# A change to a kernel

A Trainium2 kernel in raw Bass. Each change is traced through the code before it is run; then its result is given, and at the end why.

## The inputs

From the reference program:

~~~python
kernel_name = 'mk_vit_tower_d2_tok_img512_r4_8483b6'
~~~

The reference program's inputs, by name, type and shape:

~~~text
x: float32 [64, 3, 224, 224]
L0_tok_w: float32 [128, 768]
L0_tok_b: float32 [128]
L0_attn_Wq: float32 [128, 128]
L0_attn_Wk: float32 [128, 128]
L0_attn_Wv: float32 [128, 128]
L0_ffn_Wr: float32 [128, 8]
L0_ffn_W1: float32 [8, 128, 512]
L0_ffn_b1: float32 [8, 512]
L0_ffn_W2: float32 [8, 512, 128]
L0_ffn_b2: float32 [8, 128]
L1_attn_Wq: float32 [128, 128]
L1_attn_Wk: float32 [128, 128]
L1_attn_Wv: float32 [128, 128]
L1_attn_Wo: float32 [128, 128]
L1_attn_bo: float32 [128]
L1_attn_q_gamma: float32 [16]
L1_attn_q_beta: float32 [16]
L1_attn_k_gamma: float32 [16]
L1_attn_k_beta: float32 [16]
L1_ffn_Wg: float32 [128, 8]
L1_ffn_bg: float32 [8]
L1_ffn_W1: float32 [8, 128, 512]
L1_ffn_b1: float32 [8, 512]
L1_ffn_W2: float32 [8, 512, 128]
L1_ffn_b2: float32 [8, 128]
~~~

## The kernel

This version passes the check below. Parts that the changes do not touch are left out, as marked.

~~~python
from contextlib import ExitStack
import concourse.bass as bass
from concourse import mybir
ALU = mybir.AluOpType
ACT = mybir.ActivationFunctionType
F32 = mybir.dt.float32
BF16 = mybir.dt.bfloat16
X = mybir.AxisListType.X
IMAGES, CHANNELS, SIDE, PATCH = 64, 3, 224, 16
GRID = SIDE // PATCH
TOKENS = GRID * GRID
TILE = TOKENS // 2
D = 128
EXPERTS, FF = 8, 512
CHUNKS = FF // 128
ALL = IMAGES * TOKENS
UNITS = IMAGES // 2
TPU = 4
COLS = TPU * TILE
# ... lines 20 to 26 left out
def wait(eng, sem, value, apart=False):
    if isinstance(value, int) and value <= 0:
        return
    eng.wait_ge(sem, value)
    if apart and not isinstance(value, int):
        eng.sem_inc(PASSED[str(eng.engine)], 1)
class EarlyLoads:
    def __init__(self, done_sem):
        self.sem, self.pairs = done_sem, []
    def add(self, dst, src):
        self.pairs.append((dst, src))
    def issue(self, sp):
        for dst, src in self.pairs:
# ... lines 40 to 45 stand in the diff
    def then(self, ins):
        self.mark(ins)
        self.eng.wait_ge(self.sem, self.base + self.k)
    def later(self, ins):
# ... lines 50 to 52 left out
        self.eng.wait_ge(self.sem, at)
    def mark(self, ins):
        ins.then_inc(self.sem, 1)
        self.k += 1
        assert self.k <= self.per
# ... lines 58 to 61 left out
def software_pipeline(eng, emit, depth, unroll, count):
    head = -(-(depth + 2) // unroll) * unroll
    for n in range(head):
        emit(n, n)
    with eng.Fori(head // unroll, count // unroll) as j:
        for k in range(unroll):
            emit(j * unroll + k, k)
    for n in range(count, count + depth):
        emit(n, n)
def live(n, skew, count):
    return not isinstance(n, int) or 0 <= n - skew < count
def build(nc, x, L0_tok_w, L0_tok_b, L0_attn_Wq, L0_attn_Wk, L0_attn_Wv, L0_ffn_Wr, L0_ffn_W1, L0_ffn_b1,
          L0_ffn_W2, L0_ffn_b2, L1_attn_Wq, L1_attn_Wk, L1_attn_Wv, L1_attn_Wo, L1_attn_bo, L1_attn_q_gamma,
          L1_attn_q_beta, L1_attn_k_gamma, L1_attn_k_beta, L1_ffn_Wg, L1_ffn_bg, L1_ffn_W1, L1_ffn_b1,
          L1_ffn_W2, L1_ffn_b2, acc_dram):
    with ExitStack() as ctx:
        def sb(name, shape, dt=F32, where=ctx):
            return where.enter_context(nc.sbuf_tensor(name, shape, dt))
        def ps(name, shape, dt=F32, where=ctx):
            return where.enter_context(nc.psum_tensor(name, shape, dt))
        def sem(name):
            return ctx.enter_context(nc.semaphore(name))
        for e in (nc.scalar, nc.vector, nc.gpsimd, nc.sync):
            PASSED[str(e.engine)] = sem(f"passed_{len(PASSED)}")
        ident = sb("ident", [128, 128])
        ident_b = sb("ident_b", [128, 128], BF16)
        ones = sb("ones", [128, 128])
        mask_qk = sb("mask_qk", [TILE, TILE], BF16)
        halfpow = sb("halfpow", [128, 64])
        logits_dram = nc.dram_tensor("logits_scratch", [EXPERTS, ALL], F32, kind="Internal").ap()
        hd_dram = nc.dram_tensor("h_scratch", [ALL, D], F32, kind="Internal").ap()
        xn_dram = nc.dram_tensor("xn_scratch", [ALL, D], F32, kind="Internal").ap()
        rows_dram = nc.dram_tensor("rows_scratch", [EXPERTS * REGION + 512, ROW], F32, kind="Internal").ap()
        made = AttentionConstants(sb, sem, ident)
        groups = Groups(sb, sem, made.base[:, UNITS % 2, :], acc_dram, rows_dram)
        qk_gains = [g.rearrange("(s o) -> s o", o=1).unsqueeze(0).to_broadcast([HEADS, HD, 1])
                    for g in (L1_attn_q_gamma, L1_attn_q_beta, L1_attn_k_gamma, L1_attn_k_beta)]
        b_rows = lambda b: b.rearrange("e (f p) -> (e f) p", p=128)
        early = EarlyLoads(sem("early_in"))
# ... lines 101 to 103 left out
        b1n_topk, b1n_routed = (sb(f"b1n_{i}", [EXPERTS * CHUNKS, 128]) for i in range(2))
        wr_all = sb("wr_all", [128, EXPERTS])
        for i, w in enumerate((L1_attn_Wq, L1_attn_Wk, L1_attn_Wv, L1_attn_Wo)):
            early.add(attn_w[:, i, :], w)
        early.add(wg_sb[:], L1_ffn_Wg)
        early.add(bo_b[:], L1_attn_bo.unsqueeze(0).to_broadcast([TILE, D]))
        early.add(bg_b[:], L1_ffn_bg.unsqueeze(0).to_broadcast([TILE, EXPERTS]))
        for i, g in enumerate(qk_gains):
            early.add(gains[:, i:i + 1], g)
# ... lines 113 to 126 stand in the diff
                     mask_qk, halfpow, logits_dram, xn_dram):
    with ExitStack() as ph:
        S = lambda name, shape, dt=F32: sb(name, shape, dt, ph)
        P = lambda name, shape, dt=F32: ps(name, shape, dt, ph)
# ... lines 131 to 147 left out
        hT = S("hT", [D, 2, COLS])
# ... lines 149 to 175 left out
        p_embed = P("p_embed", [128, 512])
        p_htr = P("p_htr", [TILE, TPU, D])
        p_score = [P(f"p_score{i}", [TILE, 512]) for i in range(2)]
        p_ptr = [P(f"p_ptr{i}", [TILE, 512]) for i in range(2)]
        p_tr = P("p_tr", [128, 512])
        p_mm = P("p_mm", [128, 512])
# ... lines 182 to 201 left out
        with nc.Block() as block:
# ... lines 203 to 207 left out
            def _(pool):
                pool.memset(ones[:], 1.0).then_inc(consts_ready, 1)
                pool.memset(halfpow[:], -0.5).then_inc(consts_ready, 1)
                for t in (ident, ident_b, mask_qk):
                    pool.memset(t[:], 0.0).then_inc(cstep, 1)
                pool.wait_ge(cstep, 3)
                for t in (ident, ident_b):
# ... lines 215 to 243 left out
            def _(pe):
# ... lines 245 to 249 left out
                pe.transpose(p_tr[:, 0:128], t3[:, 2, :], ident[:]).then_inc(w_mm, 1)
                for j in range(half):
                    if j >= 2:
                        pe.wait_ge(w_copied, 2 + j - 1)
                    pe.transpose(p_score[j % 2][0:2 * rows, 0:128], w_sel[:, j, :], ident[:]).then_inc(w_mm, 1)
# ... lines 255 to 419 left out
        def image_there(eng, n, k):
            wait(eng, img_loaded[k % 2], (n // 2 + 1) * 16 * 12 if isinstance(n, int) else
                 (n - (k % 2)) * (16 * 6) + 16 * 12, apart=True)
            wait(eng, embedded, n - 1, apart=True)
        def emit_act(act):
            def emit(ahead, k_ahead):
                n, k = ahead - 1, k_ahead - 1
                if live(n, 1, UNITS):
# ... lines 428 to 430 left out
                    act.copy(hcur[:, (k - 1) % 4], p_htr[:]).then_inc(h_ready, 1)
                if live(n, 2, UNITS):
                    u = n - 2
                    wait(act, xd_turned, u + 1)
                    act.copy(xdT[:, (k - 2) % 2, :], p_tr[:, 0:COLS]).then_inc(xdT_ready, 1)
                    wait(act, u_ready, u + 1)
                    act.mul(uT[:, (k - 2) % 2, :], p_mm[:, 0:COLS], score_scale[:, 0:1]).then_inc(uT_ready, 1)
                if live(ahead, 0, UNITS):
                    image_there(act, ahead, k_ahead)
                    js = slice(0, half // 2)
                    act.copy(pix[:, k_ahead % 2, js, :], by_column(k_ahead, js)).then_inc(pix_ready, 1)
                if live(n, 4, UNITS):
                    u = n - 4
                    wait(act, xn2_turned, u + 1)
                    act.copy(xn2T[:, (k - 4) % 2, :], p_tr[:, 0:COLS]).then_inc(xn2T_ready, 1)
                if live(n, 3, UNITS):
                    u = n - 3
                    wait(act, probs_turned, u + 1)
                    for m in range(2):
                        act.copy(probsT[:, (k - 3) % 2, m, :], p_ptr[m][:, 0:CAUSAL]).then_inc(probsT_ready, 1)
                    wait(act, mixed, u + 1)
                    act.copy(mixT[:, (k - 3) % 2, :], p_mm[:, 0:COLS]).then_inc(mixT_ready, 1)
# ... lines 453 to 469 left out
                if live(n, 4, UNITS):
                    u = n - 4
                    wait(act, routed, u + 1)
                    if not isinstance(u, int) or u >= 2:
                        wait(act, lg_stored[k % 2], (u // 2) * 16 if isinstance(u, int) else (u - (k % 2)) * 8)
                    act.copy(lg[:, k % 2, :], p_mm[0:EXPERTS, 0:COLS]).then_inc(lg_ready, 1)
# ... lines 476 to 478 left out
        def emit_dve(dve):
            def emit(n, k):
# ... lines 481 to 516 left out
                if live(n, 3, UNITS):
# ... lines 518 to 523 left out
                    if not isinstance(u, int) or u >= 2:
                        wait(dve, h2_stored[s], (u // 2) * 16 if isinstance(u, int) else (u - s) * 8)
# ... lines 526 to 536 left out
                    if not isinstance(u, int) or u >= 2:
                        wait(dve, xn2_stored[s], (u // 2) * 16 if isinstance(u, int) else (u - s) * 8)
# ... lines 539 to 580 left out
def topk_experts(nc, sb, ps, sem, early, made, groups, wr_all, w1, b1n, w2, b2, hd_dram, ident, ones, logits_dram,
# ... lines 582 to 592 left out
    with ExitStack() as outer:
# ... lines 594 to 597 left out
        with ExitStack() as ph:
            S = lambda name, shape, dt=F32: sb(name, shape, dt, ph)
            P = lambda name, shape, dt=F32: ps(name, shape, dt, ph)
# ... lines 601 to 636 left out
            with nc.Block() as block:
# ... lines 638 to 670 left out
                def _(pe):
                    pe.wait_ge(v, 1)
                    pe.transpose(p_s[0][0:1, 0:128], col[:, 0:1], ident[:]).then_inc(pe_s, 1)
# ... lines 674 to 679 left out
                    pe.transpose(p_s[0][0:1, 128:256], col[:, 2:3], ident[:]).then_inc(pe_s, 1)
# ... lines 681 to 778 left out
        G = 512
        GT = G // 128
        PG = CAP // G
        GROUPS = EXPERTS * PG
        FC = FF // 128
        with ExitStack() as ph:
            S = lambda name, shape, dt=F32: sb(name, shape, dt, ph)
            P = lambda name, shape, dt=F32: ps(name, shape, dt, ph)
            w1e = S("w1e", [128, 2, FF])
            w2e = S("w2e", [128, 2, FC, D])
            b1T = S("b1T", [128, EXPERTS * FC])
            b2e = S("b2e", [128, 2, D])
# ... lines 791 to 794 left out
            xgT = S("xgT", [128, 2, G])
            hT = S("ffn_hT", [128, 2, FC, G])
            pr = S("pr", [128, 2, PG, GT])
            prs = S("prs", [128, 2, GT])
            yb = S("yb", [128, 2, GT, D])
            yw = S("yw", [128, 2, GT, D])
            p_x, p_y, p_l = P("p_x", [128, G]), P("p_y", [128, GT, D]), P("p_l", [128, 512])
            p_up = [P(f"p_up{i}", [128, G]) for i in range(2)]
            w_in = [sem(f"expert_in{i}") for i in range(2)]
            b1_turned, b1_ready = sem("b1_turned"), sem("b1_ready")
            take_ready, turned, xgT_ready = sem("take_ready"), sem("xg_turned"), sem("xgT_ready")
            g_in = [sem(f"tokens_in{i}") for i in range(2)]
            up, act_h, logit, exp_l, val = sem("up"), sem("gelu"), sem("slot_logit"), sem("slot_exp"), sem("slot_val")
            down, ybs, ywr = sem("down"), sem("y_biased"), sem("y_weighted")
            added = [sem(f"added{i}") for i in range(2)]
            DEPTH, UNROLL = 5, 4
            with nc.Block() as block:
                @block.sync
                def _(sp):
                    def emit(n, k):
                        if live(n, 0, GROUPS) and k % PG == 0:
# ... lines 816 to 818 left out
                            wait(sp, ybs, n - PG)
                            e1 = span(e, 1)
                            sp.dma_start(w1e[:, s, :], w1[e1].rearrange("e k f -> k (e f)")).then_inc(w_in[s], 16)
                            sp.dma_start(w2e[:, s], w2[e1].rearrange("e (f p) d -> p (e f) d", p=128)
                                         ).then_inc(w_in[s], 16)
                            sp.dma_start(b2e[:, s, :], b2[e1].to_broadcast([128, D])).then_inc(w_in[s], 16)
# ... lines 825 to 853 left out
                def _(pe):
                    def emit(n, k):
                        def lower(t):
                            if not live(n, 4, GROUPS):
                                return
                            u = n - 4
                            if t == 0:
                                wait(pe, act_h, (u + 1) * FC)
                                wait(pe, ybs, u)
                            for f in range(FC):
                                last = pe.matmul(p_y[:, t, :], hT[:, k % 2, f, t * 128:(t + 1) * 128],
                                                 w2e[:, ((k - 4) // PG) % 2, f, :], start=(f == 0), stop=(f == FC - 1))
                            if t == GT - 1:
                                last.then_inc(down, 1)
                        for f in range(FC):
                            if live(n, 3, GROUPS):
# ... lines 870 to 876 left out
                                wait(pe, act_h, u * FC + f - 1)
# ... lines 878 to 880 left out
                            if f == 1 and live(n, 2, GROUPS):
# ... lines 882 to 885 left out
                                wait(pe, xgT_ready, u)
# ... lines 887 to 889 left out
                            if f == 2 and live(n, 2, GROUPS):
                                u = n - 2
                                wait(pe, xgT_ready, u + 1)
# ... lines 893 to 900 left out
                    early.wait(pe)
                    pe.transpose(p_y[:, 0, 0:EXPERTS * FC], b1n[:], ident[0:EXPERTS * FC, 0:EXPERTS * FC]
                                 ).then_inc(b1_turned, 1)
                    pe.wait_ge(b1_ready, 1)
                    software_pipeline(pe, emit, DEPTH, UNROLL, GROUPS)
                @block.scalar
                def _(act):
                    act.wait_ge(b1_turned, 1)
                    act.copy(b1T[:], p_y[:, 0, 0:EXPERTS * FC]).then_inc(b1_ready, 1)
                    act.wait_ge(b1_ready, 1)
                    def emit(n, k):
                        for f in range(FC):
                            if live(n, 3, GROUPS):
# ... lines 914 to 917 left out
                                wait(act, up, u * FC + f + 1, apart=True)
                                act.activation(hT[:, (k - 3) % 2, f, :], p_up[f % 2][:], ACT.Gelu,
                                               bias=b1T[:, span(e * FC + f, 1)]).then_inc(act_h, 1)
                            if f == 1 and live(n, 2, GROUPS):
                                u = n - 2
                                wait(act, turned, u + 1)
                                wait(act, up, (u - 1) * FC)
                                wait(act, logit, u - 1)
                                act.copy(xgT[:, k % 2, :], p_x[:]).then_inc(xgT_ready, 1)
                        if live(n, 4, GROUPS):
                            u = n - 4
                            r = k % 2
                            wait(act, ybs, u + 1)
                            wait(act, val, u + 1)
                            if not isinstance(u, int) or u >= 2:
                                wait(act, added[r], (u // 2) * 16 * GT if isinstance(u, int) else (u - r) * (8 * GT))
# ... lines 934 to 945 left out
                def _(dve):
                    early.wait(dve)
                    def emit(n, k):
# ... lines 949 to 953 left out
                        if live(n, 4, GROUPS):
# ... lines 955 to 958 left out
                            if not isinstance(u, int) or u >= 4:
                                wait(dve, added[r], (u // 2 - 1) * 16 * GT if isinstance(u, int) else
                                     (u - r - 2) * (8 * GT))
                            if not isinstance(u, int):
# ... lines 963 to 970 left out
                            dve.tensor_tensor(yb[:, r], p_y[:], b2e[:, s, :].unsqueeze(1).to_broadcast([128, GT, D]),
                                              ALU.add).then_inc(ybs, 1)
# ... lines 973 to 976 left out
REGION = ALL + 512
ROW = D + 2
def done(eng, sem, per, u, at=None, units=UNITS, apart=False):
    if isinstance(u, int):
# ... lines 981 to 984 left out
    wait(eng, sem, u * per + (per if at is None else at), apart)
RSQRT_MAGIC = float(0x5F3759DF)
# ... lines 987 to 997 left out
class AttentionConstants:
    MADE = 8 + 4 + 3
    def __init__(self, sb, sem, ident):
        self.ident = ident
        self.center = sb("center", [D, D])
        self.head_of = sb("head_of", [D, HEADS])
        self.tri = sb("tri", [TILE, TILE], BF16)
        self.ones_b = sb("ones_b", [TILE, TILE], BF16)
        self.lower_e = sb("lower_e", [TILE, TPU, EXPERTS, EXPERTS])
        self.aux_l = sb("aux_l", [128, HEADS, TILE], BF16)
        self.aux_r = sb("aux_r", [128, 2, 2, 3 * TILE], BF16)
        self.vals = sb("vals", [TILE, 4, TPU, HEADS, 32])
        self.token = sb("token", [TILE, TPU])
        self.base = sb("region_fill", [TILE, 2, EXPERTS])
        self.cst, self.cfix = sem("a_const"), sem("a_const_fix")
    def make(self, pool):
        cst, cfix, base, token = self.cst, self.cfix, self.base, self.token
        center, head_of, tri, ones_b, lower_e = self.center, self.head_of, self.tri, self.ones_b, self.lower_e
        aux_l, aux_r, vals, ident = self.aux_l, self.aux_r, self.vals, self.ident
# ... lines 1017 to 1045 left out
                       [[0, 2], [1, TILE]], -1)
        pool.memset(vals[:, :, :, :, HD:HD + 1], 1.0).then_inc(cfix, 1)
        pool.tensor_scalar(center[:], center[:], -1.0 / HD, None, ALU.mult).then_inc(cfix, 1)
        sel[0] += 2
# ... lines 1050 to 1058 stand in the diff
        I32 = mybir.dt.int32
        self.fill, self.acc_dram, self.rows_dram = fill, acc_dram, rows_dram
        self.pad = sb("pad", [128, GT, ROW])
        self.zero_rows = sb("zero_rows", [128, GT, D])
        self.firsts = sb("firsts", [1, EXPERTS])
        self.steps = sb("steps", [1, PER_EXPERT])
        self.gnum = sb("gnum", [1, MOST])
        self.counts = sb("counts", [1, EXPERTS])
        self.more = sb("more", [1, EXPERTS, PER_EXPERT])
        self.ngroups = sb("ngroups", [1, EXPERTS])
        self.one8 = sb("one8", [1, EXPERTS])
# ... lines 1070 to 1076 stand in the diff
        self.row_tab = sb("row_tab", [1, MOST], I32)
        self.fill_tab = sb("fill_tab", [1, EXPERTS], I32)
        self.landed_f = sb("landed_f", [1, MOST + 2])
        self.landed_tab = sb("landed_tab", [1, MOST], I32)
        self.again = sb("same_expert_again", [1, MOST])
        self.tabs, self.cst, self.padded = sem("group_tables"), sem("r_const"), sem("padded")
    def constants(self, pool):
        G, GT, MOST, PER_EXPERT = self.G, self.GT, self.MOST, self.PER_EXPERT
# ... lines 1085 to 1089 left out
        pool.iota(self.steps[:], [[G, PER_EXPERT]], base=0, channel_multiplier=0, **kw).then_inc(self.cst, 1)
# ... lines 1091 to 1094 left out
        pool.iota(self.pad[:, :, D], [[128, GT]], base=ALL, channel_multiplier=1, **kw).then_inc(self.cst, 1)
    def tables(self, dve):
        G, GT, MOST, PER_EXPERT = self.G, self.GT, self.MOST, self.PER_EXPERT
        st = Steps(dve, self.tabs, 100, 0)
# ... lines 1099 to 1101 left out
        st.then(dve.tensor_tensor(self.more[:], self.counts[:].unsqueeze(2).to_broadcast([1, EXPERTS, PER_EXPERT]),
                                  self.steps[:].unsqueeze(1).to_broadcast([1, EXPERTS, PER_EXPERT]), ALU.is_gt))
        st.then(dve.tensor_reduce(self.ngroups[:], self.more[:], X, ALU.add))
        st.mark(dve.tensor_tensor_scan(self.gend[:], self.one8[:], self.ngroups[:], 0.0, ALU.mult, ALU.add))
# ... lines 1106 to 1122 stand in the diff
        st.then(dve.tensor_scalar(self.ge[:], self.ge[:], float(EXPERTS - 1), None, ALU.min))
        st.mark(dve.tensor_copy(self.expert_tab[:], self.ge[:]))
    def pad_regions(self, sp):
        G = self.G
        sp.wait_ge(self.tabs, 1)
        sp.wait_ge(self.cst, 8)
        for e in range(EXPERTS):
            at = sp.value_load(self.fill_tab[0:1, e:e + 1], min_val=e * REGION, max_val=e * REGION + ALL)
            sp.dma_start(self.rows_dram[bass.ds(at, G), :].rearrange("(t p) c -> p t c", p=128), self.pad[:]
                         ).then_inc(self.padded, 16)
        sp.dma_start(self.rows_dram[EXPERTS * REGION:EXPERTS * REGION + G, :].rearrange("(t p) c -> p t c", p=128),
                     self.pad[:]).then_inc(self.padded, 16)
        sp.dma_start(self.acc_dram[ALL:ALL + G, :].rearrange("(t p) c -> p t c", p=128), self.zero_rows[:]
# ... lines 1136 to 1142 stand in the diff
        U32 = mybir.dt.uint32
        center, head_of, tri, ones_b, lower_e = made.center, made.head_of, made.tri, made.ones_b, made.lower_e
        aux_l, aux_r, vals, token, base = made.aux_l, made.aux_r, made.vals, made.token, made.base
# ... lines 1146 to 1200 left out
        p_tr = P("a_p_tr", [128, 512])
        p_q = [P(f"a_p_q{i}", [128, 512]) for i in range(2)]
        p_max = [P(f"a_p_max{i}", [TILE, 512]) for i in range(2)]
        p_sc = [P(f"a_p_sc{i}", [TILE, 512]) for i in range(2)]
        p_av = P("a_p_av", [128, 512])
# ... lines 1206 to 1245 left out
        def dma_done(eng, sems, u, k, per=1):
            if isinstance(u, int):
                if u >= 0:
                    eng.wait_ge(sems[k % 2], (u // 2 + 1) * 16 * per)
            else:
                eng.wait_ge(sems[k % 2], (u - k % 2 + 2) * (8 * per))
        hd_view = hd_dram.rearrange("(t p) d -> p t d", p=TILE)
        acc_view = acc_dram[0:ALL, :].rearrange("(t p) d -> p t d", p=TILE)
        def sp_emit(sp):
            def emit(n, k):
# ... lines 1256 to 1261 stand in the diff
                    sp.dma_start(h3b[:, (k - 3) % 2], hd_view[:, span(u * TPU, TPU), :]
                                 ).then_inc(h3b_in[(k - 3) % 2], 16)
                if live(n, 4, UNITS):
# ... lines 1265 to 1268 left out
            groups.pad_regions(sp)
            for s in h4_stored:
                sp.wait_ge(s, 16 * UNITS // 2)
        def pe_emit(pe):
            def turn(dst, src):
                return pe.transpose(dst, src, ident[0:src.shape[0], 0:src.shape[0]])
            def emit(n, k):
                on = [live(n, i, UNITS) for i in range(7)]
                r1, r2, r3, r4, r5 = ((k - i) % 2 for i in range(1, 6))
                def max_bank(i):
# ... lines 1279 to 1289 left out
                    if b < 2:
                        pe.matmul(bank[:, 0:4 * TILE], qT_b[:, r2, o:o + TILE],
                                  k_head_b[:, r2, 4 * b:4 * b + 4, o:o + TILE], start=True, stop=False)
                        last = pe.matmul(bank[:, 0:4 * TILE], ident_b[0:TILE, 0:TILE],
                                         mask_qk[:].unsqueeze(1).to_broadcast([TILE, 4, TILE]),
                                         start=False, stop=True)
                    else:
# ... lines 1297 to 1299 left out
                        last = pe.matmul(bank[:, 0:2 * PAIR].rearrange("p (h c) -> p h c", h=2)[:, :, TILE:PAIR],
                                         ident_b[0:TILE, 0:TILE],
                                         mask_qk[:].unsqueeze(1).to_broadcast([TILE, 2, TILE]),
# ... lines 1303 to 1464 left out
            early.wait(pe)
            pe.wait_ge(made.cfix, made.MADE)
# ... lines 1467 to 1469 left out
            pe.transpose(p_tr[:, 3 * D:4 * D], w_nat[:, 3, :], ident[:]).then_inc(wmm, 1)
            pe.wait_ge(wcp, 3)
            software_pipeline(pe, emit, DEPTH, UNROLL, UNITS)
        def act_emit(act):
            def emit(n, k):
# ... lines 1475 to 1512 left out
                if on[4]:
                    done(act, av, 2, n - 4, 1)
                    done(act, o_turned, 2, n - 5)
                    act.copy(oT[:, 0].rearrange("p g c -> p (g c)"), p_av[:, 0:2 * PAIR]).then_inc(oT_ready, 1)
# ... lines 1517 to 1524 left out
                if on[4]:
                    done(act, av, 2, n - 4, 2)
                    act.copy(oT[:, 1].rearrange("p g c -> p (g c)"), p_av[:, 0:2 * PAIR]).then_inc(oT_ready, 1)
                if on[5]:
                    done(act, xn4_turned, 1, n - 5)
                    done(act, gated, 1, n - 7)
                    act.copy(xn4T[:, r5, :], p_q[0][:, 0:COLS]).then_inc(xn4T_ready, 1)
# ... lines 1532 to 1536 left out
                if on[5]:
                    done(act, ln4, N["ln4"], n - 5)
                    dma_done(act, scattered, n - 7, (k - 5) % 2, 2 * TPU)
                    act.copy(row[:, r5, 1, :, 0:D], row[:, r5, 0, :, 0:D]).then_inc(row2_ready, 1)
                exps(4, 7)
                if on[4]:
                    done(act, o2_turned, 1, n - 4)
                    act.copy(o2T[:, r4, :], p_tr[:, 0:COLS]).then_inc(o2T_ready, 1)
# ... lines 1545 to 1560 left out
                if on[0]:
                    done(act, xn_turned, 1, n)
                    done(act, qkv, 4, n - 2)
                    act.copy(xnT[:, k % 2, :], p_tr[:, 0:COLS]).then_inc(xnT_ready, 1)
# ... lines 1565 to 1568 left out
            early.wait(act)
# ... lines 1570 to 1580 left out
        def dve_emit(dve):
            def emit(n, k):
# ... lines 1583 to 1588 left out
                def maxes(lo, hi):
# ... lines 1590 to 1592 left out
                    for i in range(lo, hi):
# ... lines 1594 to 1597 left out
                        if b < 2:
                            dve.tensor_reduce(negmax[:, r2, 2 * m, 4 * b:4 * b + 4],
                                              p_max[i % 2][:, 0:4 * TILE].rearrange("p (h c) -> p h c", h=4),
                                              X, ALU.max, negate=True).then_inc(maxed, 1)
                        else:
                            h = 2 * (b - 2)
                            dve.tensor_reduce(negmax[:, r2, 2 * m + 1, h:h + 2],
                                              p_max[i % 2][:, 0:2 * PAIR].rearrange("p (h c) -> p h c", h=2),
                                              X, ALU.max, negate=True).then_inc(maxed, 1)
# ... lines 1607 to 1719 left out
                if on[0]:
# ... lines 1721 to 1726 left out
                    assert ln_st.k == N["a_ln"], ln_st.k
# ... lines 1728 to 1750 left out
            early.wait(dve)
            dve.wait_ge(made.cfix, made.MADE)
            dve.tensor_scalar(gains[:, 0:2], gains[:, 0:2], float(HD) ** -0.5, None, ALU.mult).then_inc(wcp, 1)
# ... lines 1754 to 1757 left out
            groups.tables(dve)
        def pool_emit(pool):
            def inverse_root(dst, tmp, src, scale, ready, at):
# ... lines 1761 to 1763 left out
                pool.tensor_tensor(dst, tmp, halfpow[0:TILE, 0:w], ALU.pow).then_inc(ready, 1)
            def emit(n, k):
                on = [live(n, i, UNITS) for i in range(7)]
                r1, r2, r3, r4, r5 = ((k - i) % 2 for i in range(1, 6))
                if on[4]:
# ... lines 1769 to 1771 left out
                    pool.tensor_tensor(h3o[:, r4], h3b[:, r4], bo_b[:].unsqueeze(1).to_broadcast([TILE, TPU, D]),
# ... lines 1773 to 1783 left out
                if on[6]:
# ... lines 1785 to 1787 left out
                    for c in range(2):
                        for t in range(TPU):
                            pool.indirect_dma_start(
                                rows_dram, bass.IndirectOffsetOnAxis(ap=slot_u[:, k % 2, c, t:t + 1], axis=0),
# ... lines 1792 to 1799 left out
        with nc.Block() as block:
# ... lines 1801 to 1809 left out
            @block.vector
            def _(dve):
                dve_emit(dve)
# ... lines 1813 to 1819 stand in the diff
    U32 = mybir.dt.uint32
    assert MOST % 4 == 0
    with ExitStack() as ph:
# ... lines 1823 to 1830 stand in the diff
        xg = S("r_xg", [128, 2, GT, ROW])
        xgT = S("r_xgT", [128, 2, G])
# ... lines 1833 to 1842 stand in the diff
        up, act_h, down, ybs, ywr = sem("r_up"), sem("silu"), sem("r_down"), sem("r_y_biased"), sem("r_y_weighted")
        added = [sem(f"r_added{i}") for i in range(2)]
        DEPTH, UNROLL = 3, 4
        def finish(eng, s, per, u, at=None, apart=False):
            done(eng, s, per, u, at, MOST, apart)
        def dma_done(eng, sems, u, k, per):
            if isinstance(u, int):
                if u >= 0:
                    eng.wait_ge(sems[k % 2], (min(u, MOST - 2 + k % 2) // 2 + 1) * 16 * per)
            else:
                eng.wait_ge(sems[k % 2], (u - k % 2 + 2) * (8 * per))
        with nc.Block() as block:
            @block.sync
            def _(sp):
                def emit(n, k):
                    if live(n, 0, MOST):
# ... lines 1859 to 1861 left out
                        finish(sp, turned, 1, n - 2)
                        finish(sp, split, 1, n - 2)
                        sp.dma_start(xg[:, s], rows_dram[bass.ds(r, G), :].rearrange("(t p) c -> p t c", p=128)
                                     ).then_inc(x_in[s], 16)
                        s = k % 4
# ... lines 1867 to 1876 stand in the diff
                def emit(n, k):
                    if live(n, 3, MOST):
                        u = n - 3
                        dma_done(pool, added, u - 2, (k - 5) % 2, GT)
                        if isinstance(u, int) and u < 3:
# ... lines 1882 to 1886 left out
                        finish(pool, ywr, 1, u, apart=True)
                        for t in range(GT):
                            pool.indirect_dma_start(acc_dram,
# ... lines 1890 to 1892 left out
                software_pipeline(pool, emit, DEPTH, UNROLL, MOST)
                for a in added:
                    pool.wait_ge(a, 16 * GT * MOST // 2)
# ... lines 1896 to 1918 stand in the diff
                    for f in range(FC):
                        if live(n, 1, MOST):
                            u = n - 1
                            if f == 0:
# ... lines 1923 to 1935 stand in the diff
                            for t in range(GT):
                                last = pe.transpose(p_x[:, t * 128:(t + 1) * 128], xg[:, k % 2, t, 0:D], ident[:])
                            last.then_inc(turned, 1)
                software_pipeline(pe, emit, DEPTH, UNROLL, MOST)
# ... lines 1940 to 1946 stand in the diff
                        u = n - 1
                        e = act.value_load(expert_tab[0:1, span(u, 1)], min_val=0, max_val=EXPERTS - 1)
                        finish(act, down, 1, u - 2)
# ... lines 1950 to 1961 stand in the diff
                        finish(act, ybs, 1, u)
                        finish(act, split, 1, u)
                        dma_done(act, added, u - 2, r, GT)
                        for t in range(GT):
                            last = act.mul(yw[:, r, t, :], yb[:, r, t, :], wt[:, (k - 2) % 4, t:t + 1])
# ... lines 1967 to 1969 left out
            def _(dve):
                def emit(n, k):
                    if live(n, 0, MOST):
                        dma_done(dve, x_in, n, k, 1)
                        dma_done(dve, added, n - 4, k, GT)
                        finish(dve, ywr, 1, n - 4)
                        dve.tensor_copy(wt[:, k % 4, :], xg[:, k % 2, :, D + 1])
                        dve.tensor_copy(idx[:, k % 4, :], xg[:, k % 2, :, D]).then_inc(split, 1)
                    if live(n, 2, MOST):
                        u = n - 2
                        r = k % 2
# ... lines 1981 to 1989 stand in the diff
_INS = ['x', 'L0_tok_w', 'L0_tok_b', 'L0_attn_Wq', 'L0_attn_Wk', 'L0_attn_Wv', 'L0_ffn_Wr', 'L0_ffn_W1',
        'L0_ffn_b1', 'L0_ffn_W2', 'L0_ffn_b2', 'L1_attn_Wq', 'L1_attn_Wk', 'L1_attn_Wv', 'L1_attn_Wo', 'L1_attn_bo',
        'L1_attn_q_gamma', 'L1_attn_q_beta', 'L1_attn_k_gamma', 'L1_attn_k_beta', 'L1_ffn_Wg', 'L1_ffn_bg',
        'L1_ffn_W1', 'L1_ffn_b1', 'L1_ffn_W2', 'L1_ffn_b2']
_OUTS = [((ALL + Groups.G, D), 'float32')]
def kernel(**inputs):
# ... lines 1996 to 2011 left out
    return got[0][:ALL].reshape(IMAGES, TOKENS, D)
~~~

## The check

Each version is built for the chip and then run in the instruction-level simulator with its race detector on. The run must end, and the outputs must be finite and agree with the reference within bounds. A version can fail by a data race, a semaphore race, a deadlock, NaN or inf, wrong values, a read of memory that it has not written, or a refusal by the build. The simulator fills memory that was never written with NaN and refuses most reads of bytes that still belong to an earlier tile.

## Change 1, to the kernel above

~~~diff
--- before.py
+++ after.py
@@ -40,6 +40,17 @@
             sp.dma_start(dst, src).then_inc(self.sem, 16)
     def wait(self, eng):
         eng.wait_ge(self.sem, 16 * len(self.pairs))
+class LowerWeights:
+    def __init__(self, sb, sem, w2, b2):
+        self.w2, self.b2 = w2, b2
+        self.w2e = sb("w2_all", [128, EXPERTS, CHUNKS, D])
+        self.b2e = sb("b2_all", [128, EXPERTS, D])
+        self.sem = sem("w2_all_in")
+    def load(self, sp, e):
+        sp.dma_start(self.w2e[:, e], self.w2[e].rearrange("(f p) d -> p f d", p=128)).then_inc(self.sem, 16)
+        sp.dma_start(self.b2e[:, e, :], self.b2[e:e + 1].to_broadcast([128, D])).then_inc(self.sem, 16)
+    def wait(self, eng):
+        eng.wait_ge(self.sem, 32 * EXPERTS)
 class Steps:
     def __init__(self, eng, sem, per, unit):
         self.eng, self.sem, self.base, self.k, self.per = eng, sem, unit * per, 0, per
@@ -113,14 +124,14 @@
         early.add(b1n_topk[:], b_rows(L0_ffn_b1))
         early.add(b1n_routed[:], b_rows(L1_ffn_b1))
         early.add(wr_all[:], L0_ffn_Wr)
+        lower_w = LowerWeights(sb, sem, L1_ffn_W2, L1_ffn_b2)
         embed_and_attend(nc, sb, ps, sem, early, x, L0_tok_w, L0_tok_b, L0_attn_Wq, L0_attn_Wk, L0_attn_Wv, L0_ffn_Wr,
                          hd_dram, ident, ident_b, ones, mask_qk, halfpow, logits_dram, xn_dram)
         topk_experts(nc, sb, ps, sem, early, made, groups, wr_all, L0_ffn_W1, b1n_topk, L0_ffn_W2, L0_ffn_b2, hd_dram,
                      ident, ones, logits_dram, xn_dram)
         attend_and_route(nc, sb, ps, sem, early, attn_w, wg_sb, bo_b, bg_b, gains, hd_dram, acc_dram, rows_dram,
-                         ident, ident_b, mask_qk, halfpow, made, groups)
-        routed_experts(nc, sb, ps, sem, early, L1_ffn_W1, b1n_routed, L1_ffn_W2, L1_ffn_b2, acc_dram, rows_dram, ident,
-                       groups)
+                         ident, ident_b, mask_qk, halfpow, made, groups, lower_w)
+        routed_experts(nc, sb, ps, sem, early, L1_ffn_W1, b1n_routed, lower_w, acc_dram, rows_dram, ident, groups)
 def span(start, size):
     return slice(start, start + size) if isinstance(start, int) else bass.ds(start, size)
 def embed_and_attend(nc, sb, ps, sem, early, x, w_tok, b_tok, wq, wk, wv, wr, hd_dram, ident, ident_b, ones,
@@ -1050,9 +1061,9 @@
         pool.wait_ge(cfix, sel[0])
         pool.tensor_tensor(center[:], center[:], ident[:], ALU.add).then_inc(cfix, 1)
 class Groups:
-    G = 512
+    G = 256
     GT = G // 128
-    MOST = -(-2 * ALL // G) + EXPERTS - 1
+    MOST = -(-(-(-2 * ALL // G) + EXPERTS - 1) // 4) * 4
     PER_EXPERT = -(-ALL // G)
     def __init__(self, sb, sem, fill, acc_dram, rows_dram):
         G, GT, MOST, PER_EXPERT = self.G, self.GT, self.MOST, self.PER_EXPERT
@@ -1070,7 +1081,6 @@
         self.gend = sb("gend", [1, EXPERTS])
         self.delta = sb("delta", [1, EXPERTS])
         self.passed = sb("passed", [1, MOST, EXPERTS])
-        self.passed_d = sb("passed_d", [1, MOST, EXPERTS])
         self.ge = sb("ge", [1, MOST])
         self.gr = sb("gr", [1, MOST])
         self.expert_tab = sb("expert_tab", [1, MOST], I32)
@@ -1106,17 +1116,15 @@
         st.then(dve.tensor_scalar(self.delta[:], self.ngroups[:], -float(G), float(REGION), ALU.mult, ALU.add))
         st.then(dve.tensor_tensor(self.passed[:], self.gend[:].unsqueeze(1).to_broadcast([1, MOST, EXPERTS]),
                                   self.gnum[:].unsqueeze(2).to_broadcast([1, MOST, EXPERTS]), ALU.is_le))
-        st.mark(dve.tensor_reduce(self.ge[:], self.passed[:], X, ALU.add))
-        st.then(dve.tensor_tensor(self.passed_d[:], self.passed[:], self.delta[:].unsqueeze(1).to_broadcast(
+        st.then(dve.tensor_reduce(self.ge[:], self.passed[:], X, ALU.add))
+        st.then(dve.tensor_tensor(self.passed[:], self.passed[:], self.delta[:].unsqueeze(1).to_broadcast(
             [1, MOST, EXPERTS]), ALU.mult))
-        st.then(dve.tensor_reduce(self.gr[:], self.passed_d[:], X, ALU.add))
+        st.then(dve.tensor_reduce(self.gr[:], self.passed[:], X, ALU.add))
         st.then(dve.scalar_tensor_tensor(self.gr[:], self.gnum[:], float(G), self.gr[:], ALU.mult, ALU.add))
         st.then(dve.tensor_scalar(self.gr[:], self.gr[:], float(EXPERTS * REGION), None, ALU.min))
         st.mark(dve.tensor_copy(self.row_tab[:], self.gr[:]))
         st.mark(dve.memset(self.again[:, 0:1], 0.0))
         st.then(dve.tensor_tensor(self.again[:, 1:], self.ge[:, 1:], self.ge[:, 0:MOST - 1], ALU.is_equal))
-        st.then(dve.scalar_tensor_tensor(self.again[:], self.ge[:], float(EXPERTS), self.again[:], ALU.is_lt,
-                                         ALU.mult))
         st.then(dve.scalar_tensor_tensor(self.landed_f[:, 1:MOST + 1], self.again[:], -16.0 * GT,
                                          self.landed_f[:, 1:MOST + 1], ALU.mult, ALU.add))
         st.mark(dve.tensor_copy(self.landed_tab[:], self.landed_f[:, 1:MOST + 1]))
@@ -1136,7 +1144,7 @@
                      ).then_inc(self.padded, 16)
         sp.wait_ge(self.padded, 16 * (EXPERTS + 2))
 def attend_and_route(nc, sb, ps, sem, early, w_nat, wg_sb, bo_b, bg_b, gains, hd_dram, acc_dram, rows_dram,
-                     ident, ident_b, mask_qk, halfpow, made, groups):
+                     ident, ident_b, mask_qk, halfpow, made, groups, lower_w):
     with ExitStack() as ph:
         S = lambda name, shape, dt=F32: sb(name, shape, dt, ph)
         P = lambda name, shape, dt=F32: ps(name, shape, dt, ph)
@@ -1256,6 +1264,9 @@
                 if live(n, 0, UNITS):
                     done(sp, ln, N["a_ln"], n - 2)
                     sp.dma_start(h3[:, k % 2], hd_view[:, span(n * TPU, TPU), :]).then_inc(h3_in[k % 2], 16)
+                if isinstance(n, int) and 2 <= n < 6:
+                    for e in (2 * n - 4, 2 * n - 3):
+                        lower_w.load(sp, e)
                 if live(n, 3, UNITS):
                     u = n - 3
                     done(sp, h3o_ready, 1, u - 2)
@@ -1813,7 +1824,7 @@
             @block.gpsimd
             def _(pool):
                 pool_emit(pool)
-def routed_experts(nc, sb, ps, sem, early, w1, b1n, w2, b2, acc_dram, rows_dram, ident, groups):
+def routed_experts(nc, sb, ps, sem, early, w1, b1n, lower_w, acc_dram, rows_dram, ident, groups):
     G, GT, MOST = groups.G, groups.GT, groups.MOST
     expert_tab, row_tab, landed_tab = groups.expert_tab, groups.row_tab, groups.landed_tab
     FC = FF // 128
@@ -1823,8 +1834,7 @@
         S = lambda name, shape, dt=F32: sb(name, shape, dt, ph)
         P = lambda name, shape, dt=F32: ps(name, shape, dt, ph)
         w1e = S("r_w1e", [128, 4, FF])
-        w2e = S("r_w2e", [128, EXPERTS, FC, D])
-        b2e = S("r_b2e", [128, EXPERTS, D])
+        w2e, b2e = lower_w.w2e, lower_w.b2e
         b1T = S("r_b1T", [128, EXPERTS * FC])
         idx = S("r_idx", [128, 4, GT], U32)
         wt = S("r_wt", [128, 4, GT])
@@ -1833,10 +1843,10 @@
         hT = S("r_hT", [128, 2, FC, G])
         yb = S("r_yb", [128, 2, GT, D])
         yw = S("r_yw", [128, 2, GT, D])
-        p_x, p_y = P("r_p_x", [128, G]), P("r_p_y", [128, GT, D])
-        p_up = [P(f"r_p_up{i}", [128, G]) for i in range(2)]
+        p_x = P("r_p_x", [128, 512])
+        p_y = [P(f"r_p_y{i}", [128, 512 // D, D]) for i in range(2)]
+        p_up = [P(f"r_p_up{i}", [128, 512]) for i in range(FC)]
         w_in = [sem(f"r_expert_in{i}") for i in range(4)]
-        w2_in = sem("r_w2_in")
         b1_turned, b1_ready = sem("r_b1_turned"), sem("r_b1_ready")
         x_in = [sem(f"rows_in{i}") for i in range(2)]
         split, turned, xgT_ready = sem("row_split"), sem("r_xg_turned"), sem("r_xgT_ready")
@@ -1867,10 +1877,6 @@
                         finish(sp, up, FC, n - 4)
                         sp.dma_start(w1e[:, s, :], w1[bass.ds(e, 1)].rearrange("e k f -> k (e f)")
                                      ).then_inc(w_in[s], 16)
-                    if isinstance(n, int) and 0 <= n < EXPERTS // 2:
-                        for e in (2 * n, 2 * n + 1):
-                            sp.dma_start(w2e[:, e], w2[e].rearrange("(f p) d -> p f d", p=128)).then_inc(w2_in, 16)
-                            sp.dma_start(b2e[:, e, :], b2[e:e + 1].to_broadcast([128, D])).then_inc(w2_in, 16)
                 software_pipeline(sp, emit, DEPTH, UNROLL, MOST)
             @block.gpsimd
             def _(pool):
@@ -1896,23 +1902,22 @@
             @block.tensor
             def _(pe):
                 early.wait(pe)
-                pe.transpose(p_y[:, 0, 0:EXPERTS * FC], b1n[:], ident[0:EXPERTS * FC, 0:EXPERTS * FC]
+                pe.transpose(p_y[0][:, 0, 0:EXPERTS * FC], b1n[:], ident[0:EXPERTS * FC, 0:EXPERTS * FC]
                              ).then_inc(b1_turned, 1)
                 pe.wait_ge(b1_ready, 1)
+                lower_w.wait(pe)
                 def emit(n, k):
                     if live(n, 2, MOST):
                         e = pe.value_load(expert_tab[0:1, span(n - 2, 1)], min_val=0, max_val=EXPERTS - 1)
-                        if isinstance(n, int) and n == 2:
-                            pe.wait_ge(w2_in, 32 * EXPERTS)
                     def lower(t):
                         if not live(n, 2, MOST):
                             return
                         u = n - 2
                         if t == 0:
                             finish(pe, act_h, FC, u)
-                            finish(pe, ybs, 1, u - 1)
+                            finish(pe, ybs, 1, u - 2)
                         for f in range(FC):
-                            last = pe.matmul(p_y[:, t, :], hT[:, (k - 2) % 2, f, t * 128:(t + 1) * 128],
+                            last = pe.matmul(p_y[k % 2][:, t, :], hT[:, (k - 2) % 2, f, t * 128:(t + 1) * 128],
                                              w2e[:, bass.ds(e, 1), f, :], start=(f == 0), stop=(f == FC - 1))
                         if t == GT - 1:
                             last.then_inc(down, 1)
@@ -1923,13 +1928,11 @@
                                 pe.wait_ge(w_in[(k - 1) % 4], (u // 4 + 1) * 16 if isinstance(u, int) else
                                            (u - (k - 1) % 4 + 4) * 4)
                                 finish(pe, xgT_ready, 1, u)
-                            if f >= 2:
-                                finish(pe, act_h, FC, u, f - 1)
-                            else:
-                                finish(pe, act_h, FC, u - 1, FC - 1 + f)
-                            pe.matmul(p_up[f % 2][:], w1e[:, (k - 1) % 4, f * 128:(f + 1) * 128],
+                            finish(pe, act_h, FC, u - 1, f + 1)
+                            pe.matmul(p_up[f][:, 0:G], w1e[:, (k - 1) % 4, f * 128:(f + 1) * 128],
                                       xgT[:, (k - 1) % 2, :], start=True, stop=True).then_inc(up, 1)
-                        lower(f)
+                        if f % 2:
+                            lower(f // 2)
                         if f == 1 and live(n, 0, MOST):
                             dma_done(pe, x_in, n, k, 1)
                             finish(pe, xgT_ready, 1, n - 1)
@@ -1940,7 +1943,7 @@
             @block.scalar
             def _(act):
                 act.wait_ge(b1_turned, 1)
-                act.copy(b1T[:], p_y[:, 0, 0:EXPERTS * FC]).then_inc(b1_ready, 1)
+                act.copy(b1T[:], p_y[0][:, 0, 0:EXPERTS * FC]).then_inc(b1_ready, 1)
                 act.wait_ge(b1_ready, 1)
                 def emit(n, k):
                     if live(n, 1, MOST):
@@ -1950,12 +1953,12 @@
                     for f in range(FC):
                         if live(n, 1, MOST):
                             finish(act, up, FC, u, f + 1, apart=True)
-                            act.activation(hT[:, (k - 1) % 2, f, :], p_up[f % 2][:], ACT.Silu,
+                            act.activation(hT[:, (k - 1) % 2, f, :], p_up[f][:, 0:G], ACT.Silu,
                                            bias=b1T[:, bass.ds(e * FC + f, 1)]).then_inc(act_h, 1)
                         if f == 1 and live(n, 0, MOST):
                             finish(act, turned, 1, n)
                             finish(act, up, FC, n - 2)
-                            act.copy(xgT[:, k % 2, :], p_x[:]).then_inc(xgT_ready, 1)
+                            act.copy(xgT[:, k % 2, :], p_x[:, 0:G]).then_inc(xgT_ready, 1)
                     if live(n, 2, MOST):
                         u = n - 2
                         r = k % 2
@@ -1981,9 +1984,7 @@
                         e = dve.value_load(expert_tab[0:1, span(u, 1)], min_val=0, max_val=EXPERTS - 1)
                         finish(dve, ywr, 1, u - 2)
                         finish(dve, down, 1, u, apart=True)
-                        if isinstance(n, int) and n == 2:
-                            dve.wait_ge(w2_in, 32 * EXPERTS)
-                        dve.tensor_tensor(yb[:, r], p_y[:],
+                        dve.tensor_tensor(yb[:, r], p_y[r][:, 0:GT, :],
                                           b2e[:, bass.ds(e, 1), :].to_broadcast([128, GT, D]),
                                           ALU.add).then_inc(ybs, 1)
                 software_pipeline(dve, emit, DEPTH, UNROLL, MOST)
~~~

### Trace

1. The hunks in order.
- `LowerWeights`: `w2_all` [128,8,4,128], `b2_all` [128,8,128], semaphore `w2_all_in`, created in `build`.
- `Groups`: G goes 512 to 256, GT 4 to 2, and MOST is rounded up to a multiple of 4.
- `tables`: `passed_d` is gone, the product is in place, a `mark` becomes `then`, and the `is_lt` step on `again` is gone.
- `attend_and_route`: SP issues the weight loads at n = 2..5.
- `routed_experts`: weights come from `lower_w`; PSUM is `p_x`, two `p_y`, four `p_up`; the ybs and act_h waits are altered; `lower` is called for two tiles; `w2_in` is removed with its waits on PE and DVE.

2. Constants. ALL = 64*196 = 12544. 2*ALL/256 = 98, plus 7 is 105, rounded to MOST = 108. PER_EXPERT = 49 and 49*256 = 12544. Unroll 4 gives 27 trips; the head is 8 and the loop covers 8..107. `added` ends at 16*2*54 per parity, as the final wait asks. MOST is even, as `dma_done` needs. The constants agree.

3. Regions. A region has 12544+512 rows; the pad write takes 256 rows from the fill point, enough for the partial last group. The shared tail at EXPERTS*REGION holds 256 pad rows inside the 512 allotted. `acc_dram` has ALL+256 rows, and pad indices run ALL..ALL+255. Everything is in bounds.

4. Space. The new residents take 16384 + 4096 = 20480 bytes per partition in the earlier phases. `pad` and `zero_rows` shrink by 1040 + 1024 bytes. The remaining allocations are left out, so no total can be formed. PSUM in the last phase is 1 + 2 + 4 = 7 banks of 8, each tensor one full bank.

5. Weight loads. Are all 16 issued? `isinstance(n, int) and 2 <= n < 6` gives experts 0..7 if the head exceeds 5. Seven stages are used (`on` has 7 entries), so a depth of at least 6 puts the head at 8 or more. Sixteen DMAs of 16 make 256 = 32*8, the full total, which leaves no partial count to mistake. The destinations are new buffers with no earlier readers. PE does `lower_w.wait(pe)` before any matmul. DVE lost its direct wait, but it reads `b2e` after `finish(dve, down, 1, u, apart=True)`, and `down` comes from a PE matmul issued behind that wait. The order is carried.

6. Table steps. Can the in-place product hurt `ge`? The reduce is now `then`, so it completes before `passed` is overwritten; the product completes before the `gr` reduce. Same-index elementwise overwrite is sound. For a dummy group all eight experts are passed: gr = 8*REGION + 256*(n - total), clamped to 8*REGION.

7. `p_up`. At u=0 there is no wait on u-1. At u=5, f=2, PE waits act_h >= 4*4+3 = 19, which is Silu f=2 of group 4, the last reader of bank 2. At u=107 the count is 106*4+f+1. Only the bank that ACT has finished with is written, so no collision occurs here.

8. `p_y`. Group u uses bank u%2. `finish(pe, ybs, 1, u - 2)` for u=5 asks ybs >= 4, so group 3 has been read from bank 1. DVE reads `p_y[r]` with r = k%2, the same bank. The b1 transpose in `p_y[0]` is followed by `b1_ready`. The t=0 accumulation ends before t=1 starts, and by the Trainium skill's PSUM page a start clears the bits and not the data, so t=0 survives.

9. `lower(f // 2)` runs at f=1 and f=3, giving t=0 and 1; `down` fires at t=1 = GT-1. Does a cycle arise? PE trip 6, f=0 needs act_h 17, from ACT trip 5. At f=1, `lower(0)` needs act_h 20 for group 4, also from ACT trip 5, whose inputs are `up` 20 and `turned` 6 from PE trip 5. ACT reaches trip 5 after its trip 4 tail: ybs 3, from DVE after `down` 3 in PE trip 4. No cycle. hT slot reuse is held by `finish(act, down, 1, u - 2)`, and xgT slot reuse by `up` of n-2.

10. The removed `is_lt` step. What does `again` do? It is `ge[n] == ge[n-1]`, and where it is 1 the entry `landed_f[n+1]` drops by 16*GT, one whole group on a parity semaphore. The initial fill of `landed_f` and the POOL lines 1882-1886 that use the table are left out, but the subtraction fits a wait on group u-1 being skipped when both groups belong to one expert. Tokens within one expert are distinct, so that skip is sound for real groups.

11. What of dummies? Real groups total at most 105, so 105, 106 and 107 are always dummies. For each, `ge` = 8 before the later `min`. The old step multiplied `again` by (ge < 8) and made it 0, keeping the full wait. Now the first dummy differs from its predecessor and waits, while each following one has 8 == 8, `again` = 1, and its threshold is 32 lower.

12. Do their scatters overlap? Every dummy reads the same tail pad rows, whose index column is `base=ALL` plus 128t + p. Group 106 tile 0 and group 107 tile 0 both accumulate into acc rows ALL..ALL+127; tile 1 repeats this on ALL+128..ALL+255.

13. Is there another order between scatters 106 and 107? POOL has `dma_done(pool, added, u - 2, ...)`: for u=107 it covers 105. `ywr` 107 comes from ACT, which waits `added` for u-2 as well. DVE waits n-4. Nothing printed waits for 106. Issue on one queue does not order completion: the Trainium skill's DMA page says an accumulate reads its destination and writes later, so any other write landing in between is lost, and it asks for a wait on the earlier DMA's semaphore. These are two accumulates on the same DRAM bytes with nothing between them.

14. Could this show as wrong values instead? The pad data appear to be zeros, and rows past ALL are cut by `got[0][:ALL]`, so the returned part would stay right. Only the race detector would object. Same-expert scatters already go unordered in the passing code on disjoint rows, so row addresses must matter if scatters are tracked at all.

15. Weighing. The PSUM, weight-prefetch and semaphore changes close. The dropped `ALU.is_lt` factor leaves consecutive dummy groups accumulating into the same rows of `acc_dram` unordered, whatever the routing, since at least three dummies exist. The forecast is a data race in DRAM; the residual doubt lies in the hidden POOL lines, the unseen SBUF total, and how indirect accumulates are tracked.

Verdict before the run: it fails with a data race (chance of passing: 14 in 100).

### Result

The version failed with a data race.

~~~text
RaceCondition: Single-core race (core 0)
READ(out_0_dram) without proper synchronization with prior op WRITE(out_0_dram) that updates r_added0 to 1616, but this READ only waited on r_added0 >= 1600. Both are SDMA packets (numbered per (queue, engine) ring, over the whole run, in the order their producers registered them): prior is packet #584 on SWDGE queue 0 (qPoolDynamic) engine 0; current is packet #586 on SWDGE queue 0 (qPoolDynamic) engine 0: same ring (engine 0), but no packet from #584 up to (not including) #586 carries DMB, and a bit on the later packet itself orders nothing before it. Remedy: DMB on the earlier packet (or on [cut]
Prior Instruction I-13555 :  PL DMACopy out=[dt.float32@out_0_dram_set:[[128, 12800], [1, 128]]] in=[dt.float32@r_yw_set:[[512, 128], [1, 128]], dt.uint32@r_idx_set:[[8, 128], [1, 1]], R[Pool_last_index_13553]] queue=qPoolDynamic mode=Copy oob_is_err=True cce_op=AluOpType.add single_packet=False ant_dge_precooked=False  update:S[r_added0]+=16
Current Instruction I-13475 :  PL DMACopy out=[dt.float32@out_0_dram_set:[[128, 12800], [1, 128]]] in=[dt.float32@r_yw_set+256:[[512, 128], [1, 128]], dt.uint32@r_idx_set+2:[[8, 128], [1, 1]], R[Pool_last_index_13473]] queue=qPoolDynamic mode=Copy oob_is_err=True cce_op=AluOpType.add single_packet=False ant_dge_precooked=False  update:S[r_added1]+=16
~~~

## Trying a fix

Steps 11 to 13 found it: groups 100 (`r_yw_set`) and 101 (`r_yw_set+256`) are evidently dummies. Group 101 waited only for `r_added0` >= 1600, which is 1632 less 16*GT = 32; the message is cut. The repair must zero `again` where `ge` is 8.

~~~diff
--- before.py
+++ after.py
@@ -1126,4 +1126,6 @@
         st.mark(dve.memset(self.again[:, 0:1], 0.0))
         st.then(dve.tensor_tensor(self.again[:, 1:], self.ge[:, 1:], self.ge[:, 0:MOST - 1], ALU.is_equal))
+        st.then(dve.scalar_tensor_tensor(self.again[:], self.ge[:], float(EXPERTS), self.again[:], ALU.is_lt,
+                                         ALU.mult))
         st.then(dve.scalar_tensor_tensor(self.landed_f[:, 1:MOST + 1], self.again[:], -16.0 * GT,
                                          self.landed_f[:, 1:MOST + 1], ALU.mult, ALU.add))
~~~

With `again` zero for dummies, group 101 waits for `r_added0` >= 1632, so both scatters of group 100 have landed before it adds to the same rows. `ge` is still unclamped at that step. One more table step stays within the 100 allowed, and no buffer is added. The doubt left is a second fault in the last dummy groups or the final waits, which the race may have hidden; their counts close, so a pass is likely. Chance of passing: 92 in 100.

The patched version passed the check.

The run confirms that restoring the `ALU.is_lt` factor ends the race; the patched version was not run on a chip. The patch cures the fault. It gives up the dropped table step and the overlap of consecutive dummy scatters. Separate rows in `acc_dram` for each dummy group would be another place to mend. Each dummy group would then also need its own pad rows in `rows_dram`, since all of them now read the same indices, so both tensors would grow. The other hunks of the change passed together with the factor restored; none was tested alone.

## Why change 1 failed

The Trainium skill's DMA page decides: an accumulate reads its destination and writes later, so the next one on those bytes needs the earlier completion. One ring does not order a read after an earlier write. Before the change the `ALU.is_lt` factor kept the full wait between dummies.

On a chip additions could be lost, but only in rows from ALL upward, which `got[0][:ALL]` cuts off. The returned result is unharmed by the code.

The trace in hindsight. The forecast was right. Steps 11 to 13 decided it. Their pair 106 and 107 is a valid instance of the same arithmetic.

Step 2 is false in "Unroll 4 gives 27 trips": `Fori(head // unroll, count // unroll)` runs from 2 to 27, which is 25 trips; 27 counts the head too. The range 8..107 is correct.

Step 5 leaned on an unseen depth and unroll in the attention phase, step 10 on unseen POOL lines and the unseen fill of `landed_f`, and step 14 on unseen pad contents. The message bears out that `r_added0` gates the next group's scatter. The patched version passes while it still skips the wait within one expert, which fits indirect accumulates being tracked by row, though the access patterns in the message name the whole tensor.

To carry over. When a factor is dropped from a computed wait threshold, evaluate the table for padding entries too: dummy groups may match the "same expert" test yet share rows, so the disjointness that excuses a skipped wait before an accumulating DMA does not hold for them.
